# Four-layer model: attention, state-space scan, ternary and expert feed-forward

A Trainium2 kernel in Tile, and a series of changes to it. Each change is traced through the code, then its result is given.

The kernel carries sixteen 128-row token tiles `xs`, two sequences of 1024 tokens, through four layers: two attention layers, a state-space scan with a ternary feed-forward, and attention with a two-of-sixteen expert layer. Large weights are loaded from the sync queue into the seven slots of pool `ring`, tag `w`, and a slot changes hands when the last reader of its tile is done. TensorE writes PSUM tiles of short-lived pools, and the Vector and Scalar engines evacuate them, with GpSimd doing masks, gating products and the row scatter to `sent`. Tile derives the semaphores from the reads and writes of each tile, while `tc.keep_in_program_order` holds the wrapped matmuls and transposes to the order of the code.

## The inputs

The reference program's inputs, by name, type and shape:

~~~text
L0_attn_x: float32 [2, 1024, 256]
L0_attn_Wq: float32 [256, 256]
L0_attn_Wk: float32 [256, 256]
L0_attn_Wv: float32 [256, 256]
L0_attn_Wo: float32 [256, 256]
L0_ffn_w_gate_up: float32 [2048, 256]
L0_ffn_w_down: float32 [256, 1024]
L1_attn_Wq: float32 [2048, 256]
L1_attn_Wk: float32 [512, 256]
L1_attn_Wv: float32 [512, 256]
L1_attn_Wo: float32 [256, 2048]
L1_attn_Wkc: float32 [32, 128]
L1_attn_Wgslc: float32 [16, 256]
L1_attn_Wgswa: float32 [16, 256]
L1_ffn_w_gate: float32 [1024, 256]
L1_ffn_w_up: float32 [1024, 256]
L1_ffn_w_down: float32 [256, 1024]
L2_attn_W_in: float32 [256, 4640]
L2_attn_b_in: float32 [4640]
L2_attn_conv_w: float32 [2560, 4]
L2_attn_conv_b: float32 [2560]
L2_attn_A_log: float32 [32]
L2_attn_D_param: float32 [32]
L2_attn_dt_bias: float32 [32]
L2_attn_norm_w: float32 [2048]
L2_attn_W_out: float32 [2048, 256]
L2_attn_b_out: float32 [256]
L2_attn_mup_vector: float32 [4640]
L2_ffn_w1: float32 [704, 256]
L2_ffn_w2: float32 [704, 256]
L2_ffn_w3: float32 [256, 704]
L3_attn_Ws: float32 [256, 32]
L3_attn_Wa: float32 [256, 32]
L3_attn_Wo: float32 [256, 256]
L3_attn_bo: float32 [256]
L3_ffn_router_w: float32 [256, 16]
L3_ffn_W1: float32 [16, 256, 512]
L3_ffn_W2: float32 [16, 512, 256]
~~~

## The kernel

This version passes the check below. Parts that the changes do not touch are left out, as marked.

~~~python
import math
from contextlib import ExitStack
import concourse.bass as bass
import concourse.tile as tile
from concourse import mybir
from concourse._compat import with_exitstack
F32, I32, U32 = mybir.dt.float32, mybir.dt.int32, mybir.dt.uint32
AF = mybir.ActivationFunctionType
ALU = mybir.AluOpType
AX = mybir.AxisListType
PSUM = bass.MemoryType.PSUM
P = 128
B, T, D = 2, 1024, 256
NT = B * T // P
NB = B * T // 512
TPB = 4
QT = T // P
NSLOT = 47
EPS = 1e-5
NEG = -1e30
C_ID, C_NEG, C_GT, C_LE, C_ONE, C_SEL = 0, 128, 256, 384, 512, 640
C_COLS = 776
@with_exitstack
def kernel_body(ctx: ExitStack, tc: tile.TileContext, a: dict, out: bass.AP):
    nc = tc.nc
    V, S, G, PE = nc.vector, nc.scalar, nc.gpsimd, nc.tensor
    keep = ctx.enter_context(tc.tile_pool(name="keep", bufs=1))
    ring = ctx.enter_context(tc.tile_pool(name="ring", bufs=7))
    dram = ctx.enter_context(tc.tile_pool(name="dram", bufs=1, space=bass.MemoryType.DRAM))
    def load(dst, src):
        nc.sync.dma_start(out=dst, in_=src)
    def slot(name):
        return ring.tile([P, 2048], F32, tag="w", name=name)
    def part(t, at, k, m):
        return t[:, at : at + k * m].rearrange("p (k m) -> p k m", k=k)
    def rows(src):
        return src.rearrange("(k p) m -> p k m", p=P)
    def kept(name, shape):
        return keep.tile(shape, F32, tag=name, name=name)
# ... lines 40 to 53 left out
    sent = dram.tile([NSLOT * P, D], F32, tag="sent", name="sent")
    done = dram.tile([NSLOT * P, D], F32, tag="done", name="done")
    eps_t = kept("eps", [P, 1])
    V.memset(eps_t, EPS)
    def norm(pool, psum, layer, xn_bufs):
        xns, xnT = [], []
        for blk in range(NB):
            mv = pool.tile([P, TPB, 2], F32, tag="mv", name=f"mv{layer}_{blk}", bufs=2)
            for t in range(TPB):
                st = pool.tile([P, 6], F32, tag="st", name=f"st{layer}_{blk}_{t}", bufs=2)
                V.bn_stats(st, xs[blk * TPB + t])
                V.bn_aggr(mv[:, t, :], st)
            sd = pool.tile([P, TPB], F32, tag="sd", name=f"sd{layer}_{blk}", bufs=2)
            S.activation(sd, mv[:, :, 1], AF.Sqrt, bias=eps_t)
            rs = pool.tile([P, TPB], F32, tag="rs", name=f"rs{layer}_{blk}", bufs=2)
            V.reciprocal(rs, sd)
            for t in range(TPB):
                i = blk * TPB + t
                xn = pool.tile([P, D], F32, tag="xn", name=f"xn{layer}_{i}", bufs=xn_bufs)
# ... lines 73 to 76 left out
            xt = keep.tile([P, 2, 512], F32, tag=f"xnT{blk}", name=f"xnT{layer}_{blk}")
            for k in range(2):
                pt = psum.tile([P, TPB, P], F32, tag="A", name=f"ln_ps{layer}_{blk}_{k}")
# ... lines 80 to 84 left out
    def tok(xnT, i, k):
        return xnT[i // TPB][:, k, (i % TPB) * P : (i % TPB + 1) * P]
    def mm(out_, lhsT, rhs, first, last):
        PE.matmul(out_, lhsT=lhsT, rhs=rhs, start=first, stop=last)
    def add_to_x(i, ps):
        V.tensor_tensor(xs[i], ps, xs[i], ALU.add)
    def psum_pool(name):
        return tc.tile_pool(name=name, bufs=2, space=PSUM, reuse_waits="tile")
    def work_pool(name):
        return tc.tile_pool(name=name, bufs=2, reuse_waits="tile")
    turn = [0]
    def evacuate(dst, src):
        turn[0] += 1
        if turn[0] % 2:
# ... lines 99 to 101 left out
    def softmax(pool, sc, n, pr, total, name):
        V.tensor_tensor(sc[:, n - P : n], sc[:, n - P : n], negmask, ALU.add)
        nmax = pool.tile([P, 1], F32, tag="nmax", name=f"nmax{name}", bufs=4)
        V.tensor_reduce(nmax, sc[:, :n], axis=AX.X, op=ALU.max, negate=True)
        S.activation(pr, sc[:, :n], AF.Exp, bias=nmax, accum_out=total)
    def ffn(pool, psum, xnT, layer, nh, gate_w, up_w, down_w, func):
        for blk in range(NB):
            hs = []
            for h, n in enumerate(nh):
                gp = psum.tile([P, 512], F32, tag="A", name=f"g{layer}_{blk}_{h}")
                up = psum.tile([P, 512], F32, tag="S", name=f"u{layer}_{blk}_{h}")
# ... lines 113 to 116 left out
                sg = pool.tile([P, 512], F32, tag="sg", name=f"sg{layer}_{blk}_{h}", bufs=3)
                S.activation(sg[:n], gp[:n], func)
                hT = pool.tile([P, 512], F32, tag="hT", name=f"hT{layer}_{blk}_{h}", bufs=12)
                V.tensor_tensor(hT[:n], up[:n], sg[:n], ALU.mult)
                hs.append(hT)
            for t in range(TPB):
                op = psum.tile([P, D], F32, tag="O", name=f"d{layer}_{blk}_{t}")
# ... lines 124 to 149 left out
    with work_pool("l0") as pool, tc.tile_pool(
        name="l0_ps", bufs=1, space=PSUM, reuse_waits="tile"
    ) as psum:
        tabs = pool.tile([P, 2, T], F32, tag="tabs", name="tabs0", bufs=1)
# ... lines 154 to 159 left out
        turned = [
            [dram.tile([2 * P, T], F32, tag=f"{what}{b}", name=f"{what}{b}") for what in ("qd", "kd")]
            for b in range(B)
        ]
        nms = [pool.tile([P, 4, 4, 32], F32, tag=f"nm{n}", name=f"nm0_{n}", bufs=1) for n in range(2)]
        for nm in nms:
            G.memset(nm, 0.0)
        acc = psum.tile([P, 2, 256], F32, tag="O", name="acc0")
        def banks(of, n_, name):
            return [of.tile([P, 512], F32, tag=f"{name}{n}", name=f"{name}{n}") for n in range(n_)]
        m0 = banks(psum, 1, "m0_")[0]
        free = [m0]
        def pe(out_, lhsT, rhs, first, last):
            tc.keep_in_program_order(PE.matmul(out_, lhsT=lhsT, rhs=rhs, start=first, stop=last))
        def pe_t(out_, in_):
            tc.keep_in_program_order(PE.transpose(out_, in_, ident))
        def bank():
            free.append(free.pop(0))
            return free[-1]
        def rotary(b, w_, c):
# ... lines 180 to 186 left out
            rot = pool.tile([P, 2, 256], F32, tag="rot", name=f"rot{w_}{b}_{c}", bufs=3)
            t2 = pool.tile([P, 2, 256], F32, tag="t2", name=f"t2{w_}{b}_{c}")
# ... lines 189 to 196 left out
        def fetch(b, g):
            both = []
            for w_ in range(2):
                t_ = pool.tile([P, T], F32, tag="qk", name=f"qk{b}_{g}_{w_}", bufs=8)
# ... lines 201 to 205 left out
        def values(b, j):
            vp = bank().rearrange("p (t d) -> p t d", t=2)
            for t in range(2):
                for k in range(2):
                    pe(vp[:, t], tok(xnT, b * QT + 2 * j + t, k), wv0[:, k, :], k == 0, k == 1)
            for t in range(2):
                v = pool.tile([P, 16 * 17 + 15], F32, tag="v", name=f"v0_{b}_{2 * j + t}", bufs=10)
                G.memset(v, 1.0)
                S.copy(
                    v[:, :272].rearrange("p (h c) -> p h c", c=17)[:, :, 1:],
                    vp[:, t].rearrange("p (h c) -> p h c", c=16),
                )
                vs[b, 2 * j + t] = v
        def maxima(mx, b, g, qt, c, w):
# ... lines 220 to 232 left out
            else:
                m2 = pool.tile([P, 4, 1], F32, tag="m2", name=f"m2{b}{g}{qt}{c}", bufs=4)
# ... lines 235 to 242 left out
        def scores(sc, b, pair, jp, qc, kb):
            at = max(kb - 2 * qc, 0) * P
            w = 256 - at
            q0 = 256 * qc + at
            for gi in range(2):
                q, k = qk[b, 2 * pair + gi]
                for jj in range(2):
                    r = slice(32 * (2 * jp + jj), 32 * (2 * jp + jj) + 32)
                    pe(sc[:, jj, gi, :w], k[r, kb * P : (kb + 1) * P], q[r, q0 : q0 + w], True, True)
            pT = pool.tile([P, 2, 2, 256], F32, tag="pT", name=f"pT{b}_{pair}_{jp}_{qc}_{kb}", bufs=3)
            S.activation(pT[:, :, :, :w], sc[:, :, :, :w], AF.Exp, scale=0.25)
            if kb >= 2 * qc:
                pm = pT.rearrange("p j g q -> p (j g) q")[:, :, :P]
                G.affine_select(
                    pm, pm, pattern=[[0, 4], [1, P]],
                    compare_op=ALU.is_ge, fill=0.0, base=0, channel_multiplier=-1,
                )
            return pT
# ... lines 261 to 271 left out
        def keep_sums(b, pair, jp, qc, kb):
            if kb == 2 * qc + 1:
                if qc == 0:
                    os_[b, pair, jp] = pool.tile([P, T], F32, tag="o", name=f"oT{b}_{pair}_{jp}", bufs=4)
                S.copy(os_[b, pair, jp][:, 256 * qc : 256 * qc + 256], acc[:, qc % 2, :])
        def divide(b, pair, jp, h):
# ... lines 278 to 282 left out
            rc = pool.tile([P, 16], F32, tag="rc", name=f"rc0_{n_}")
            V.reciprocal(rc, ot.rearrange("p t (s r) -> p (t s) r", r=32)[:, :, 0])
            rx = pool.tile([P, 16, 32], F32, tag="t2", name=f"rx0_{n_}")
# ... lines 286 to 300 left out
        def hidden(blk, h):
# ... lines 302 to 307 left out
            th = pool.tile([P, 256], F32, tag="th", name=f"th{blk}_{h}")
            S.activation(th, ps[:, 0], AF.Tanh, scale=0.5)
            V.scalar_tensor_tensor(th, th, 1.0, ps[:, 0], op0=ALU.add, op1=ALU.mult)
            hT = pool.tile([P, 256], F32, tag="hT", name=f"hT{blk}_{h}", bufs=10)
            V.tensor_tensor(hT, ps[:, 1], th, ALU.mult)
            hid[blk, h] = hT
        def down(blk, t):
            op = bank()[:, :D]
            def some(h0):
                for h in range(h0, h0 + 4):
                    pe(op, hid[blk, h][:, t * P : (t + 1) * P], dn0[:, h, :], h == 0, h == 7)
                if h0 == 0:
                    return 1.7, lambda: some(4)
                add_to_x(2 * blk + t, op)
            return some(0)
# ... lines 323 to 363 left out
        LEAD, PER = 30, 40
        waiting = [None]
        def round_(n, mx, sc):
            m = n - LEAD
# ... lines 368 to 401 left out
        def phase(name):
            return tc.tile_pool(name=name, bufs=1, space=PSUM, reuse_waits="tile")
# ... lines 404 to 407 left out
        with phase("l0_max") as xp:
            mx = xp.tile([P, 4, 512], F32, tag="X", name="mx0")
# ... lines 410 to 416 left out
            with phase("l0_sc") as yp:
                sc = yp.tile([P, 2, 2, 256], F32, tag="Y", name="sc0")
# ... lines 419 to 435 left out
    with work_pool("l1n") as pool, psum_pool("l1n_ps") as psum:
        none = pool.tile([P, D], F32, tag="none", name="none", bufs=1)
# ... lines 438 to 444 left out
    with work_pool("l1") as pool, tc.tile_pool(
        name="l1_ps", bufs=1, space=PSUM, reuse_waits="tile"
    ) as psum:
        tabs = pool.tile([P, 2, T], F32, tag="tabs", name="tabs1", bufs=1)
        load(tabs, a["L1_rope"])
        gu1, dn1 = load_swiglu(a["L1_gu"], a["L1_dn"], 1)
        def pe(out_, lhsT, rhs, first, last):
            tc.keep_in_program_order(PE.matmul(out_, lhsT=lhsT, rhs=rhs, start=first, stop=last))
        def pe_t(out_, in_):
            tc.keep_in_program_order(PE.transpose(out_, in_, ident))
        m1 = psum.tile([P, 512], F32, tag="M", name="m1")
        free = [m1]
        def bank():
            free.append(free.pop(0))
            return free[-1]
        gate = pool.tile([P, NT, 16], F32, tag="gate", name="gate1", bufs=1)
        def gates1():
# ... lines 462 to 465 left out
            sg = pool.tile([P, NT, 32], F32, tag="t2", name="sg1")
            S.activation(sg, gp, AF.Sigmoid)
            V.tensor_tensor(gate, sg[:, :, :16], sg[:, :, 16:], ALU.add)
        def rope(dst, ps, cols, name):
            V.tensor_tensor(dst, ps, tabs[:, 0, cols], ALU.mult)
            t2 = pool.tile([P, 512], F32, tag="t2", name=f"t2{name}")
# ... lines 472 to 476 left out
        def key(b, g, h):
            if (b, g) not in kTs:
                kTs[b, g] = pool.tile([P, T], F32, tag="k1", name=f"kT1_{b}_{g}")
# ... lines 480 to 484 left out
        def query(b, g, j, h):
            if (b, g, j) not in qTs:
                qTs[b, g, j] = pool.tile([P, T], F32, tag="q1", name=f"qT1_{b}_{g}_{j}", bufs=8)
# ... lines 488 to 493 left out
        def value(b, g, h):
            if (b, g) not in vgs:
                vgs[b, g] = pool.tile([P, QT, P], F32, tag="v1", name=f"v1_{b}_{g}")
# ... lines 497 to 507 left out
        def phase(name):
            return tc.tile_pool(name=name, bufs=1, space=PSUM, reuse_waits="tile")
        with phase("l1_open") as some:
            free[1:] = [some.tile([P, 512], F32, tag=f"o{n}", name=f"o1_{n}") for n in range(6)]
# ... lines 512 to 515 left out
        with phase("l1_main") as main:
            def scores(b, g, qt, j):
                n = (qt + 1) * P
                i = b * QT + qt
                nm = f"1_{b}_{g}_{qt}_{j}"
                sc = main.tile([P, T], F32, tag="S", name=f"sc{nm}", bufs=2)
                for c in range(0, n, 512):
                    cols = slice(c, min(c + 512, n))
                    pe(sc[:, cols], qTs[b, g, j][:, qt * P : n], kTs[b, g][:, cols], True, True)
                long = n > 512
                pr = pool.tile([P, 512 * (1 + long)], F32, tag=f"pr{long}", name=f"pr{nm}", bufs=7)
                total = pool.tile([P, 1], F32, tag="total", name=f"total{nm}", bufs=4)
                softmax(pool, sc, n, pr[:, :n], total, nm)
                r = pool.tile([P, 1], F32, tag="r", name=f"r{nm}", bufs=4)
                V.reciprocal(r, total)
                G.tensor_scalar(
                    pr[:, :n], pr[:, :n], r, gate[:, i, 4 * g + j : 4 * g + j + 1],
                    op0=ALU.mult, op1=ALU.mult,
                )
                return pr
            def outputs(b, g, qt, prs):
                nm = f"1_{b}_{g}_{qt}"
                made = {}
                def turn(kb):
                    tp = main.tile([P, 4, P], F32, tag="T", name=f"tp{nm}_{kb}", bufs=2)
                    for j in range(4):
                        pe_t(tp[:, j, :], prs[j][:, kb * P : (kb + 1) * P])
                    made[kb] = pool.tile([P, 4, P], F32, tag="pT1", name=f"pT{nm}_{kb}", bufs=3)
                    with tc.high_priority():
                        (V.tensor_copy if kb % 2 else S.copy)(made[kb], tp)
                def product(kb):
                    if kb == 0:
                        made["op"] = main.tile([P, 4, P], F32, tag="O", name=f"op{nm}")
                    op = made["op"]
                    pe(
                        op.rearrange("p j q -> p (j q)"), vgs[b, g][:, kb, :],
                        made[kb].rearrange("p j q -> p (j q)"), kb == 0, kb == qt,
                    )
                    if kb == qt:
                        oT = pool.tile([P, 4, P], F32, tag="oT1", name=f"oT{nm}")
                        with tc.high_priority():
                            S.copy(oT, op)
                        soon.append((1.75, lambda: project(oT)))
                def project(oT):
                    yp = bank()[:, :D]
                    for j in range(4):
                        h = 4 * g + j
                        pe(yp, oT[:, j, :], w1o[h // 8][:, h % 8, :], j == 0, j == 3)
                    add_to_x(b * QT + qt, yp)
                pieces = [(0.44, lambda: turn(0))]
                for kb in range(qt + 1):
                    if kb < qt:
                        pieces.append((0.44, lambda kb=kb: turn(kb + 1)))
                    pieces.append((0.86, lambda kb=kb: product(kb)))
                return pieces
            early, late, soon, fills = {}, {}, [], []
            UNIT, owed, since, u = 3.5, 0.0, 0.0, 0
            def unit(make):
                nonlocal owed, since
                for _, work in early.pop(u, []):
                    work()
                took, pr = make()
                took += sum(cost for cost, _ in late.get(u, []))
                fills[0:0] = soon
                soon.clear()
                owed += UNIT - took
                since += took
                if fills and owed > 0 and since > 2.2:
                    cost, work = fills.pop(0)
                    owed -= cost
                    since = 0.0
                    work()
                for _, work in late.pop(u, []):
                    work()
                return pr
            for n, (b, g) in enumerate(groups):
                due = [(1.75, work) for work in projections(*groups[n + 1])] if n + 1 < len(groups) else []
                fills += due
                for qt in (7, 0, 6, 1, 5, 2, 4, 3):
# ... lines 595 to 607 left out
                    for piece in pieces:
                        late[min(at + int(used / share), at + 3)].append(piece)
                        used += piece[0]
                while due and due[-1] in fills:
                    fills.pop(0)[1]()
            while early or late or soon or fills:
                unit(lambda: (2.5, None))
                u += 1
    tc.no_sync_barrier()
    w2z = [slot(f"w2z{k}") for k in range(2)]
    w2x = [slot(f"w2x{k}") for k in range(2)]
    w2s = slot("w2r")
    w2r, rest2 = part(w2s, 0, 2, 544), w2s[:, 1088:]
    w2o = [part(slot(f"w2o{k}"), 0, 8, D) for k in range(2)]
    for k in range(2):
        load(w2x[k], a["L2_win"][k * P : (k + 1) * P, 2048:4096])
    load(w2r, rows(a["L2_win"][:, 4096:4640]))
    for k in range(2):
        load(w2z[k], a["L2_win"][k * P : (k + 1) * P, 0:2048])
    for k in range(2):
        load(w2o[k], rows(a["L2_wout"][k * 1024 : (k + 1) * 1024, :]))
    pf = rest2[:, 0 : 172]
    load(pf, a["L2_pf"])
    b_f, mup_f = pf[:, 0:36], pf[:, 36:72]
# ... lines 632 to 643 left out
    with work_pool("l2") as pool, tc.tile_pool(
        name="l2_ps", bufs=2, space=PSUM, reuse_waits="tile"
    ) as psum:
# ... lines 647 to 658 left out
        for f in range(16):
            w = w2o[f // 8][:, f % 8, :]
            S.activation(w, w, AF.Copy, scale=nw[:, f : f + 1])
        def pe(out_, lhsT, rhs, first, last):
            tc.keep_in_program_order(PE.matmul(out_, lhsT=lhsT, rhs=rhs, start=first, stop=last))
        def pe_t(out_, in_):
# ... lines 665 to 667 left out
        def small(tag, blk, shape=(P, 2, 32), bufs=1):
            return pool.tile(list(shape), F32, tag=tag, name=f"{tag}_{blk}", bufs=bufs)
        def bank(tag, shape, name, bufs=2):
            return psum.tile(shape, F32, tag=tag, name=name, bufs=bufs)
        hist = pool.tile([P, 20, 3], F32, tag="hist", name="hist", bufs=1)
        state = pool.tile([P, 2, 4, 64], F32, tag="state", name="state", bufs=1)
        N2, PB = 8, 4
        quads, bcs, dts, gates = {}, {}, {}, {}
        def tokens(blk):
            c = 256 * (blk % 2)
            return xnT[blk // 2], slice(c, c + 256)
# ... lines 679 to 717 left out
        def project(blk, f):
            xb, cols = tokens(blk)
            if f >= 16:
                if f == 16:
                    bcs[blk] = pool.tile([P, 4, 256], F32, tag="bc", name=f"bc_{blk}")
                dst = bcs[blk][:, f - 16 : f - 14, :]
            else:
                q, half = (f % 8) // 2, f // 8
                if half == 0:
                    quads[blk, q] = pool.tile([P, 4, 256], F32, tag="xx", name=f"xx_{blk}_{q}", bufs=11)
# ... lines 728 to 734 left out
            xp = pool.tile([P, 2, 259], F32, tag="xp", name=f"xp{blk}_{f}")
# ... lines 736 to 757 left out
        def silu(t_):
            tf = t_.rearrange("p f t -> p (f t)")
            act(tf, tf, AF.Silu)
        made = {}
        def prepare(blk, t, hs, fill, now):
# ... lines 763 to 769 left out
            def decay(q, a):
                g = q + 4 * a
                dm = pool.tile([P, 4, P], F32, tag="dm", name=f"dm{nm}_{g}")
# ... lines 773 to 778 left out
                ml = pool.tile([P, 4, P], F32, tag="ml", name=f"ml{nm}_{g}", bufs=6)
                act(ml, lp, AF.Exp)
                c["ml"][q, a] = ml
            def times_dt(q):
# ... lines 783 to 785 left out
                xd = pool.tile([P, 8, 64], F32, tag="xd", name=f"xd{nm}_{q}", bufs=3)
# ... lines 787 to 793 left out
            def from_start(a):
                dAx = pool.tile([P, 4, 4, 32], F32, tag="dAx", name=f"dAx{nm}_{a}")
# ... lines 796 to 800 left out
                cd = pool.tile([P, 4, P], F32, tag="cd", name=f"cd{nm}_{a}", bufs=3)
                act(cd, rp, AF.Exp)
                if a == 0:
                    c["carry"] = pool.tile([P, 2, 4], F32, tag="carry", name=f"carry{nm}")
# ... lines 805 to 809 left out
            def to_end():
                ep = bank("S", [P, 32], f"ep{nm}")
                pe(ep, gt, dAc, True, True)
                de = pool.tile([P, 32], F32, tag="de", name=f"de{nm}")
# ... lines 814 to 817 left out
                bt = pool.tile([P, 2, P], F32, tag="bt", name=f"bt{nm}")
# ... lines 819 to 852 left out
        def scan(blk, t, hs):
# ... lines 854 to 859 left out
            if not last:
                for q in qs:
                    xe = pool.tile([P, 8, 64], F32, tag="xe", name=f"xe{nm}_{q}")
# ... lines 863 to 878 left out
            if not first:
                for a in range(2):
                    for j in range(0, 4, 2):
                        for jj in (j, j + 1):
                            for n, q in enumerate(qs):
                                r = slice(32 * q, 32 * q + 32)
                                pe(
                                    dst(n, a, jj), state[r, a, jj, :], c["cd"][a][r, jj, :], False,
                                    a == 1 and jj >= 2,
                                )
            for n, q in enumerate(qs):
                for a in range(2):
                    for f in range(2):
                        y, g = quads[blk, q][:, 2 * a + f, ct], 2 * q + 8 * a + f
                        with tc.high_priority():
                            V.scalar_tensor_tensor(
                                y, y, Dp[:, g : g + 1], yps[n][:, a, f], op0=ALU.mult, op1=ALU.add
                            )
            if not last:
                if hs == 0:
                    c["sp"] = bank("T", [P, 2, 256], f"sp{nm}", bufs=1)
                for a in range(2):
                    for q in qs:
                        r = slice(32 * q, 32 * q + 32)
                        pe(
                            c["sp"][r, a, :], c["bt"][:, a, r],
                            c["xe", q][:, 4 * a : 4 * a + 4, :].rearrange("p h c -> p (h c)"), True, True,
                        )
                if hs == 1:
                    sf = state.rearrange("p a h c -> p (a h) c")
                    V.tensor_tensor(
                        sf, sf,
                        c["carry"].rearrange("p a j -> p (a j)").unsqueeze(2).to_broadcast([P, 8, 64]), ALU.mult,
                    )
                    V.tensor_tensor(sf, c["sp"].rearrange("p a (h c) -> p (a h) c", h=4), sf, ALU.add)
        def gate(blk, f):
            xb, cols = tokens(blk)
            q, half = (f % 8) // 2, f // 8
            y = quads[blk, q][:, 2 * half : 2 * half + 2, :]
            zp = bank("A", [P, 2, 256], f"zp{blk}_{f}")
            for n in range(2):
                for k in range(2):
                    pe(zp[:, n], w2z[k][:, (f + n) * P : (f + n + 1) * P], xb[:, k, cols], k == 0, k == 1)
            zs = pool.tile([P, 2, 256], F32, tag="zs", name=f"zs{blk}_{f}", bufs=3)
            for n in range(2):
                g = f + n
                act(zs[:, n], zp[:, n], AF.Silu, bias=bm[:, g : g + 1], scale=mup_f[:, g : g + 1])
            G.tensor_tensor(y, y, zs, ALU.mult)
            gates[blk, f] = zs, y
# ... lines 928 to 939 left out
        def sums(blk):
            qs = pool.tile([8, 256], F32, tag="qs", name=f"qs_{blk}", bufs=1)
            V.tensor_copy(qs, gates[blk][0:8, :])
            gates[blk] = qs
        def scales(blk):
# ... lines 945 to 949 left out
            rs = pool.tile([P, 2, 8], F32, tag="rs2", name=f"rs2_{blk}")
# ... lines 951 to 953 left out
        def output(blk, t, gs):
# ... lines 955 to 962 left out
            for n, g in enumerate(gs):
                x = xs[2 * blk + t]
                with tc.high_priority():
                    V.scalar_tensor_tensor(
                        x, op[:, n], gates[blk][:, t, g : g + 1], x, op0=ALU.mult, op1=ALU.add
                    )
        V.memset(hist, 0.0)
        V.memset(state, 0.0)
        xorder = [2 * q + 8 * half for q in range(4) for half in range(2)]
        steps2(0)
# ... lines 973 to 975 left out
        for q in range(4):
            silu(quads[0, q])
        prepare(0, 0, 0, lambda: None, lambda: None)
        for blk in range(N2 + 1):
            for i in range(4):
                t, hs = i // 2, i % 2
                work = []
                nxt, prv = blk + 1, blk - 1
                old = prv >= 0
                def outputs(t):
                    return [lambda t=t, q=q: output(prv, t, (q, q + 4)) for q in range(4)]
                if i == 0 and 0 < blk < N2:
                    work += [lambda: silu(quads[blk, 2]), lambda: silu(quads[blk, 3])]
                new = []
                if nxt < N2:
                    pairs = ([16, 18], xorder[0:2], xorder[2:5], xorder[5:8])[i]
                    new = [lambda f=f: project(nxt, f) for f in pairs]
                other = []
                if old and i < 2:
                    for n in range(4 * i, 4 * i + 4):
                        def gated(n=n):
                            gate(prv, xorder[n])
                            if n:
                                square(prv, xorder[n - 1])
# ... lines 1000 to 1042 left out
    tc.no_sync_barrier()
    def pe(out_, lhsT, rhs, first, last):
        tc.keep_in_program_order(PE.matmul(out_, lhsT=lhsT, rhs=rhs, start=first, stop=last))
    def pe_t(out_, in_):
        tc.keep_in_program_order(PE.transpose(out_, in_, ident))
    osrc = out.rearrange("b (i p) d -> (b i) p d", p=P)
    with work_pool("l3") as pool, tc.tile_pool(
        name="l3_ps", bufs=2, space=PSUM, reuse_waits="tile"
    ) as shared:
        def bank(name):
            return shared.tile([P, 512], F32, tag="M", name=name)
        def one(tag, shape, dt=F32):
            return pool.tile(shape, dt, tag=tag, name=tag, bufs=1)
# ... lines 1056 to 1073 left out
        def normalise(blk):
            mv = pool.tile([P, TPB, 2], F32, tag="mv", name=f"mv3_{blk}")
            for t in range(TPB):
                st = pool.tile([P, 6], F32, tag="st", name=f"st3_{blk}_{t}")
                V.bn_stats(st, xs[blk * TPB + t])
                V.bn_aggr(mv[:, t, :], st)
            sd = pool.tile([P, TPB], F32, tag="sd", name=f"sd3_{blk}")
            S.activation(sd, mv[:, :, 1], AF.Sqrt, bias=eps_t)
            rs = pool.tile([P, TPB], F32, tag="rs", name=f"rs3_{blk}")
            V.reciprocal(rs, sd)
            for t in range(TPB):
                i = blk * TPB + t
                xns[i] = one(f"xn{i}", [P, D])
                (G if t % 2 else V).tensor_scalar(
                    xns[i], xs[i], mv[:, t, 0:1], rs[:, t : t + 1], op0=ALU.subtract, op1=ALU.mult
                )
            for t in range(TPB):
                i = blk * TPB + t
                G.tensor_tensor(xs[i], xs[i], bo3, ALU.add)
        def turned(blk, k):
            if k == 0:
                xnT3[blk] = keep.tile([P, 2, 512], F32, tag=f"xnT{blk}", name=f"xnT3_{blk}")
            pt = bank(f"ln3_{blk}_{k}")
            for t in range(TPB):
                pe_t(pt[:, t * P : (t + 1) * P], xns[blk * TPB + t][:, k * P : (k + 1) * P])
            S.copy(xnT3[blk][:, k, :], pt)
        idx = eidx.unsqueeze(1).to_broadcast([P, TPB, 16])
        def route(blk):
            rp = bank(f"rt{blk}")[:, : TPB * 16].rearrange("p (t e) -> p t e", t=TPB)
# ... lines 1103 to 1105 left out
            lg = pool.tile([P, TPB, 16], F32, tag="lg", name=f"lg{blk}")
            V.tensor_copy(lg, rp)
            for r in range(2):
# ... lines 1109 to 1111 left out
                at = pool.tile([P, TPB, 16], F32, tag="at", name=f"at{blk}_{r}")
                V.tensor_tensor(at, lg, wide, ALU.is_equal)
                V.tensor_tensor(at, at, idx, ALU.mult)
                fi = pool.tile([P, TPB], F32, tag="fi", name=f"fi{blk}_{r}")
# ... lines 1116 to 1122 left out
        def count(blk):
            cols = slice(blk * 8, blk * 8 + 8)
            hm = hot[:, cols, :]
            cp = bank(f"cnt{blk}")[:, :256].rearrange("p (w j e) -> p w j e", w=2, j=8)
            for w_, by in enumerate((ones, le)):
                pe(cp[:, w_].rearrange("p j e -> p (j e)"), by, hm.rearrange("p j e -> p (j e)"), True, True)
            for j in range(8):
                at = blk * 8 + j
                V.tensor_tensor(acc[:, at + 1, :], cp[:, 0, j], acc[:, at, :], ALU.add)
            place = pool.tile([P, 8, 16], F32, tag="place", name=f"place{blk}")
            V.tensor_tensor(place, cp[:, 1], acc[:, cols, :], ALU.add)
            V.tensor_tensor(place, place, hm, ALU.mult)
            V.tensor_reduce(posl[:, cols], place, axis=AX.X, op=ALU.add)
        posi = one("posi", [P, 32], U32)
        whoi = one("whoi", [P, NSLOT], I32)
        def places():
            ends = [one(f"ends{n}", [P, 8 + 16]) for n in range(2)]
            for n in range(2):
                V.memset(ends[n], 0.0)
            more = one("more", [P, 16, 16])
            V.tensor_tensor(
                more, acc[:, 32, :].unsqueeze(2).to_broadcast([P, 16, 16]),
                steps[:, 0:16].unsqueeze(1).to_broadcast([P, 16, 16]), ALU.is_gt,
            )
            nsl = one("nsl", [P, 16])
            V.tensor_reduce(nsl, more, axis=AX.X, op=ALU.add)
            V.tensor_copy(ends[0][:, 8:24], nsl)
            for n, by in enumerate((1, 2, 4, 8)):
                V.tensor_tensor(
                    ends[(n + 1) % 2][:, 8:24], ends[n % 2][:, 8:24], ends[n % 2][:, 8 - by : 24 - by],
                    ALU.add,
                )
            end = ends[0][:, 8:24]
            base = one("base", [P, 16])
            V.tensor_tensor(base, end, nsl, ALU.subtract)
            V.tensor_scalar(base, base, 128.0, -1.0, op0=ALU.mult, op1=ALU.add)
            first = one("first", [P, 32, 16])
            V.tensor_tensor(first, hot, base.unsqueeze(1).to_broadcast([P, 32, 16]), ALU.mult)
            pos = one("pos", [P, 32])
            V.tensor_reduce(pos, first, axis=AX.X, op=ALU.add)
            V.tensor_tensor(pos, pos, posl, ALU.add)
            V.tensor_copy(posi, pos)
            past = one("past", [P, NSLOT, 16])
            V.tensor_tensor(
                past, steps[:, 16:].unsqueeze(2).to_broadcast([P, NSLOT, 16]),
                end.unsqueeze(1).to_broadcast([P, NSLOT, 16]), ALU.is_ge,
            )
            who = one("who", [P, NSLOT])
            V.tensor_reduce(who, past, axis=AX.X, op=ALU.add)
            V.tensor_scalar_min(who, who, 15.0)
            V.tensor_copy(whoi, who)
        def send():
            for i in range(NT):
                for r in range(2):
                    j = column(r, i)
                    it = G.indirect_dma_start(
                        out=sent, out_offset=bass.IndirectOffsetOnAxis(ap=posi[:, j : j + 1], axis=0),
                        in_=xns[i], in_offset=None, bounds_check=NSLOT * P - 1, oob_is_err=False,
                    )
                    tc.declare_no_dep(it.ins, group="sends", reason="rows of different places")
                    tc.add_to_no_dep_group("sends", it.ins)
        def shares():
            p2 = one("p2", [P, NT])
            V.tensor_tensor(p2, tops[:, 1], tops[:, 0], ALU.subtract)
            S.activation(p2, p2, AF.Exp)
            p1 = one("p1", [P, NT])
            V.tensor_scalar_add(p1, p2, 1.0)
            V.reciprocal(p1, p1)
            V.tensor_tensor(p2, p2, p1, ALU.mult)
            return p1, p2
        def state_action(b, h):
            cols = slice(h * 512, (h + 1) * 512)
            pp = bank(f"sa{b}_{h}")
            for k in range(2):
                pe(pp[:64], w3sa[:, k, :], xnT3[2 * b + h][:, k, :], k == 0, k == 1)
            S.activation(sTs[b][0:32, cols], pp[0:32], AF.Copy, scale=1.0 / math.sqrt(32.0))
            S.copy(aTs[b][0:32, cols], pp[32:64])
        xws = {}
        def values(i, by=None):
            vp = bank(f"xw{i}")[:, :D]
            for k in range(2):
                pe(vp, tok(xnT3, i, k), w3o[:, k, :], k == 0, k == 1)
            xws[i] = pool.tile([P, D], F32, tag=f"xw{i % QT}", name=f"xw{i}", bufs=1)
            (by or evacuate)(xws[i], vp)
        def attend(b, ps, wp, qts):
            prs, ahead = {}, list(qts)
            def scores():
                qt = ahead.pop(0)
                n, i = (qt + 1) * P, b * QT + qt
                sc = ps.tile([P, T], F32, tag="S", name=f"sc3_{i}")
                for c in range(0, n, 512):
                    cols = slice(c, min(c + 512, n))
                    pe(sc[:, cols], sTs[b][:, qt * P : n], aTs[b][:, cols], True, True)
                pr = wp.tile([P, T], F32, tag="pr3", name=f"pr3_{i}", bufs=3)
                total = wp.tile([P, 1], F32, tag="total3", name=f"total3_{i}", bufs=4)
                softmax(wp, sc, n, pr[:, :n], total, f"3_{i}")
                r = wp.tile([P, 1], F32, tag="r3", name=f"r3_{i}", bufs=4)
                V.reciprocal(r, total)
                prs[qt] = pr, r
            scores()
            yield
            scores()
            yield
            for qt in qts:
                i = b * QT + qt
                pr, r = prs.pop(qt)
                made = {}
                def turn(c):
                    m = min(4, qt + 1 - c)
                    tp = ps.tile([P, 4, P], F32, tag="T", name=f"tp3_{i}_{c}")
                    for kb in range(m):
                        pe_t(tp[:, kb, :], pr[:, (c + kb) * P : (c + kb + 1) * P])
                    made[c] = wp.tile([P, 4, P], F32, tag="pT3", name=f"pT3_{i}_{c}", bufs=3)
                    with tc.high_priority():
                        evacuate(made[c][:, :m, :], tp[:, :m, :])
                turn(0)
                yield
                if ahead:
                    scores()
                    yield
                op = bank(f"op3_{i}")[:, :D]
                for c in range(0, qt + 1, 4):
                    if c + 4 <= qt:
                        turn(c + 4)
                        yield
                    for kb in range(c, min(c + 4, qt + 1)):
                        pe(op, made[c][:, kb - c, :], xws[b * QT + kb], kb == 0, kb == qt)
                    yield
                V.scalar_tensor_tensor(xs[i], op, r, xs[i], op0=ALU.mult, op1=ALU.add)
                yield i
        with work_pool("ffn2") as fp, tc.tile_pool(
            name="ffn2_ps", bufs=2, space=PSUM, reuse_waits="tile"
        ) as psum:
            tern = {}
            for name, shape in (("w1", (P, 2, 704)), ("w2", (P, 2, 704)), ("w3", (P, 6, D))):
                p_, k, m = shape
                wt = part(slot(f"q{name}"), 0, k, m)
                if name == "w3":
                    G.memset(wt[64:P, 5, :], 0.0)
                    load(wt[:, 0:5, :], rows(a["L2_w3"][0:640, :]))
                    load(wt[0:64, 5, :], a["L2_w3"][640:704, :])
                else:
                    load(wt, rows(a[f"L2_{name}"]))
                ab = fp.tile([P, 1], F32, tag="ab", name=f"ab{name}")
                V.tensor_reduce(ab, wt, axis=AX.XY, op=ALU.add, apply_absolute_value=True)
                tp = psum.tile([P, 1], F32, tag="O", name=f"abp{name}")
                mm(tp, ones, ab, True, True)
                th = fp.tile([P, 2], F32, tag="th", name=f"th{name}")
                V.tensor_scalar(th[:, 0:1], tp, 1.0 / (704 * 256), 1e-8, op0=ALU.mult, op1=ALU.add)
                V.tensor_scalar_mul(th[:, 1:2], th[:, 0:1], -0.5)
                V.tensor_scalar_mul(th[:, 0:1], th[:, 0:1], 0.5)
                wf = wt.rearrange("p k m -> p (k m)")
                low = fp.tile([P, k * m], F32, tag="low", name=f"low{name}")
                V.tensor_scalar(low, wf, th[:, 1:2], None, op0=ALU.is_lt)
                V.scalar_tensor_tensor(wf, wf, th[:, 0:1], low, op0=ALU.is_gt, op1=ALU.subtract)
                tern[name] = wt
            load(w3sa, rows(a["L3_wsa"]))
            load(w3o, rows(a["L3_wo"]))
            load(wr, rows(a["L3_router"]))
            load(bo3, a["L3_bo"].partition_broadcast(P))
            load(eidx, a["eidx"].partition_broadcast(P))
            load(steps, a["steps"].partition_broadcast(P))
            nh = [P] * 5 + [64]
            hs = {}
            def gated(blk, h):
                n, hc = nh[h], slice(h * P, h * P + nh[h])
                gp = psum.tile([P, 512], F32, tag="G", name=f"g2_{blk}_{h}")
                up = psum.tile([P, 512], F32, tag="U", name=f"u2_{blk}_{h}")
                for ps, w in ((gp, tern["w1"]), (up, tern["w2"])):
                    for k in range(2):
                        pe(ps[:n], w[:, k, hc], xnT[blk][:, k, :], k == 0, k == 1)
                sg = fp.tile([P, 512], F32, tag="sg", name=f"sg2_{blk}_{h}", bufs=3)
                S.activation(sg[:n], gp[:n], AF.Sigmoid)
                hs[blk, h] = fp.tile([P, 512], F32, tag="hT", name=f"hT2_{blk}_{h}", bufs=13)
                V.tensor_tensor(hs[blk, h][:n], up[:n], sg[:n], ALU.mult)
            def down(blk, t):
                op = psum.tile([P, D], F32, tag="O", name=f"d2_{blk}_{t}")
                for h, n in enumerate(nh):
                    pe(op, hs[blk, h][:n, t * P : (t + 1) * P], tern["w3"][:n, h, :], h == 0, h == 5)
                add_to_x(blk * TPB + t, op)
            beside = []
            for blk in range(NB):
                for h in range(6):
                    gated(blk, h)
                    if h == 0 and blk:
                        for t in range(TPB):
                            down(blk - 1, t)
                        normalise(blk - 1)
                        beside = [
                            lambda k=k, blk=blk: turned(blk - 1, k) for k in range(2)
                        ] + [lambda blk=blk: route(blk - 1), lambda blk=blk: count(blk - 1)]
                    elif h > 1 and beside:
                        beside.pop(0)()
            last = NB - 1
            for h in range(2):
                state_action(0, h)
            for t in range(TPB):
                down(last, t)
            normalise(last)
            for i in range(4):
                values(i, S.copy)
            for k in range(2):
                turned(last, k)
            for i in (4, 5):
                values(i, S.copy)
            route(last)
            for i in (6, 7):
                values(i, S.copy)
        with work_pool("l3w") as wp:
            with tc.tile_pool(name="at0_ps", bufs=2, space=PSUM, reuse_waits="tile") as psum:
                first = attend(0, psum, wp, range(QT))
                for _ in range(5):
                    next(first)
                count(last)
                places()
                send()
                for _ in first:
                    pass
                p1, p2 = shares()
                for h in range(2):
                    state_action(1, h)
                for i in range(QT, NT):
                    values(i)
                for _ in attend(1, psum, wp, range(5)):
                    pass
            with tc.tile_pool(name="moe_ps", bufs=2, space=PSUM, reuse_waits="tile") as psum:
                w1s, w2s, xgTs, ehs = {}, {}, {}, {}
                def fetch(s):
                    ex = nc.sync.value_load(whoi[0:1, s : s + 1], min_val=0, max_val=15)
                    we = slot(f"we{s}")
                    w1s[s], w2s[s] = part(we, 0, 2, 512), part(we, 1024, 4, D)
                    load(w1s[s], a["L3_W1"][bass.ds(ex, 1)].rearrange("e (k p) m -> p (e k) m", p=P))
                    load(w2s[s], a["L3_W2"][bass.ds(ex, 1)].rearrange("e (k p) m -> p (e k) m", p=P))
                def tokens(s):
                    xg = wp.tile([P, D], F32, tag="xg", name=f"xg{s}", bufs=4)
                    load(xg, sent[s * P : (s + 1) * P, :])
                    tp = psum.tile([P, 2, P], F32, tag="X", name=f"xgp{s}")
                    for k in range(2):
                        pe_t(tp[:, k, :], xg[:, k * P : (k + 1) * P])
                    xgTs[s] = wp.tile([P, 2, P], F32, tag="xgT", name=f"xgT{s}", bufs=3)
                    V.tensor_copy(xgTs[s], tp)
                def up(s):
                    hp = psum.tile([P, 4, P], F32, tag="H", name=f"hp{s}")
# ... lines 1366 to 1368 left out
                    ehs[s] = wp.tile([P, 4, P], F32, tag="eh", name=f"eh{s}", bufs=3)
                    S.activation(ehs[s], hp, AF.Silu)
                def back(s):
                    op = psum.tile([P, D], F32, tag="E", name=f"eo{s}")
                    for h in range(4):
                        pe(op, ehs[s][:, h, :], w2s[s][:, h, :], h == 0, h == 3)
                    y = wp.tile([P, D], F32, tag="ey", name=f"ey{s}", bufs=4)
# ... lines 1376 to 1385 left out
            with tc.tile_pool(name="at1_ps", bufs=2, space=PSUM, reuse_waits="tile") as psum:
                def collect(i):
                    for r, pr_ in enumerate((p1, p2)):
                        y = wp.tile([P, D], F32, tag="back", name=f"back{i}_{r}", bufs=8)
# ... lines 1390 to 1434 left out
    def halves(w):
        return w.reshape(16, 2, 8, D).transpose(1, 2, 0, 3).reshape(256, D).T
# ... lines 1437 to 1483 left out
def kernel(**inputs):
# ... lines 1485 to 1488 left out
    for name, v in _laid_out(inputs).items():
        arrays[f"in_{name}"] = v
        args[name] = nc.dram_tensor(
            f"in_{name}", v.shape, mybir.dt.from_np(v.dtype), kind="ExternalInput"
        ).ap()
    out = nc.dram_tensor("out_0", (B, T, D), F32, kind="ExternalOutput").ap()
# ... lines 1495 to 1498 left out
~~~

## The check

Each version is built for the chip and then run in the instruction-level simulator with its race detector on. The run must end, and the outputs must be finite and agree with the reference within bounds. A version can fail by a data race (a PSUM bank conflict among them), a semaphore race, a deadlock, NaN or inf, wrong values, a read of memory that it has not written, or a refusal by the build. The simulator fills memory that was never written with NaN and refuses most reads of bytes that still belong to an earlier tile. Tile gives a tile its slot at its first write; tiles of one tag take their slots in the order in which the code first writes them, while other ready work may be reordered; a deadlock over slots is found when the kernel is built.

## Change 1, to the kernel above

This one passes the check and is taken as given; some later changes start from it.

~~~diff
--- before.py
+++ after.py
@@ -976,10 +976,50 @@
         for q in range(4):
             silu(quads[0, q])
         prepare(0, 0, 0, lambda: None, lambda: None)
+        tern = {}
+        shapes = {"w1": (2, 704), "w2": (2, 704), "w3": (6, D)}
+        ab, th = rest2[:, 696:699], rest2[:, 700:706].rearrange("p (w n) -> p w n", w=2)
+        def fetch_ternary(*names):
+            for name in names:
+                k, m = shapes[name]
+                wt = part(slot(f"q{name}"), 0, k, m)
+                if name == "w3":
+                    G.memset(wt[64:P, 5, :], 0.0)
+                    load(wt[:, 0:5, :], rows(a["L2_w3"][0:640, :]))
+                    load(wt[0:64, 5, :], a["L2_w3"][640:704, :])
+                else:
+                    load(wt, rows(a[f"L2_{name}"]))
+                tern[name] = wt
+        def sizes(n):
+            V.tensor_reduce(
+                ab[:, n : n + 1], tern[f"w{n + 1}"], axis=AX.XY, op=ALU.add, apply_absolute_value=True
+            )
+        def thresholds(ns, tp):
+            pe(tp, ones, ab[:, ns], True, True)
+            V.tensor_scalar(th[:, 0, ns], tp, 1.0 / (704 * 256), 1e-8, op0=ALU.mult, op1=ALU.add)
+            V.tensor_scalar_mul(th[:, 1, ns], th[:, 0, ns], -0.5)
+            V.tensor_scalar_mul(th[:, 0, ns], th[:, 0, ns], 0.5)
+        def ternary(pool, n):
+            wf = tern[f"w{n + 1}"].rearrange("p k m -> p (k m)")
+            low = pool.tile([P, 1536], F32, tag="low", name=f"low{n}", bufs=1)[:, : wf.shape[1]]
+            V.tensor_scalar(low, wf, th[:, 1, n : n + 1], None, op0=ALU.is_lt)
+            V.scalar_tensor_tensor(wf, wf, th[:, 0, n : n + 1], low, op0=ALU.is_gt, op1=ALU.subtract)
         for blk in range(N2 + 1):
             for i in range(4):
                 t, hs = i // 2, i % 2
                 work = []
+                if blk == N2 - 1:
+                    if i == 0:
+                        fetch_ternary("w1", "w2")
+                    elif i > 1:
+                        sizes(i - 2)
+                if blk == N2:
+                    if i == 0:
+                        thresholds(slice(0, 2), bank("A", [P, 2], "abp"))
+                    if i < 2:
+                        ternary(pool, i)
+                    if i == 2:
+                        fetch_ternary("w3")
                 nxt, prv = blk + 1, blk - 1
                 old = prv >= 0
                 def outputs(t):
@@ -1253,29 +1293,6 @@
         with work_pool("ffn2") as fp, tc.tile_pool(
             name="ffn2_ps", bufs=2, space=PSUM, reuse_waits="tile"
         ) as psum:
-            tern = {}
-            for name, shape in (("w1", (P, 2, 704)), ("w2", (P, 2, 704)), ("w3", (P, 6, D))):
-                p_, k, m = shape
-                wt = part(slot(f"q{name}"), 0, k, m)
-                if name == "w3":
-                    G.memset(wt[64:P, 5, :], 0.0)
-                    load(wt[:, 0:5, :], rows(a["L2_w3"][0:640, :]))
-                    load(wt[0:64, 5, :], a["L2_w3"][640:704, :])
-                else:
-                    load(wt, rows(a[f"L2_{name}"]))
-                ab = fp.tile([P, 1], F32, tag="ab", name=f"ab{name}")
-                V.tensor_reduce(ab, wt, axis=AX.XY, op=ALU.add, apply_absolute_value=True)
-                tp = psum.tile([P, 1], F32, tag="O", name=f"abp{name}")
-                mm(tp, ones, ab, True, True)
-                th = fp.tile([P, 2], F32, tag="th", name=f"th{name}")
-                V.tensor_scalar(th[:, 0:1], tp, 1.0 / (704 * 256), 1e-8, op0=ALU.mult, op1=ALU.add)
-                V.tensor_scalar_mul(th[:, 1:2], th[:, 0:1], -0.5)
-                V.tensor_scalar_mul(th[:, 0:1], th[:, 0:1], 0.5)
-                wf = wt.rearrange("p k m -> p (k m)")
-                low = fp.tile([P, k * m], F32, tag="low", name=f"low{name}")
-                V.tensor_scalar(low, wf, th[:, 1:2], None, op0=ALU.is_lt)
-                V.scalar_tensor_tensor(wf, wf, th[:, 0:1], low, op0=ALU.is_gt, op1=ALU.subtract)
-                tern[name] = wt
             load(w3sa, rows(a["L3_wsa"]))
             load(w3o, rows(a["L3_wo"]))
             load(wr, rows(a["L3_router"]))
@@ -1300,7 +1317,11 @@
                 for h, n in enumerate(nh):
                     pe(op, hs[blk, h][:n, t * P : (t + 1) * P], tern["w3"][:n, h, :], h == 0, h == 5)
                 add_to_x(blk * TPB + t, op)
-            beside = []
+            def last_ternary():
+                sizes(2)
+                thresholds(slice(2, 3), psum.tile([P, 1], F32, tag="O", name="abp3"))
+                ternary(fp, 2)
+            beside = [last_ternary]
             for blk in range(NB):
                 for h in range(6):
                     gated(blk, h)
~~~

## Change 2, to the kernel above

~~~diff
--- before.py
+++ after.py
@@ -1084,7 +1084,7 @@
             for t in range(TPB):
                 i = blk * TPB + t
                 xns[i] = one(f"xn{i}", [P, D])
-                (G if t % 2 else V).tensor_scalar(
+                (G if t % 2 and blk < NB - 1 else V).tensor_scalar(
                     xns[i], xs[i], mv[:, t, 0:1], rs[:, t : t + 1], op0=ALU.subtract, op1=ALU.mult
                 )
             for t in range(TPB):
@@ -1163,9 +1163,11 @@
             V.tensor_tensor(pos, pos, posl, ALU.add)
             V.tensor_copy(posi, pos)
             past = one("past", [P, NSLOT, 16])
-            V.tensor_tensor(
-                past, steps[:, 16:].unsqueeze(2).to_broadcast([P, NSLOT, 16]),
-                end.unsqueeze(1).to_broadcast([P, NSLOT, 16]), ALU.is_ge,
+            tc.keep_in_program_order(
+                V.tensor_tensor(
+                    past, steps[:, 16:].unsqueeze(2).to_broadcast([P, NSLOT, 16]),
+                    end.unsqueeze(1).to_broadcast([P, NSLOT, 16]), ALU.is_ge,
+                )
             )
             who = one("who", [P, NSLOT])
             V.tensor_reduce(who, past, axis=AX.X, op=ALU.add)
~~~

The change computes all of the last block's `xns` tiles on the Vector engine and wraps the `past` comparison in `keep_in_program_order`. Two things are to be checked: whether each read of `xs[i]` for `xns[i]` completes before GpSimd adds `bo3` to `xs[i]`, and whether `past` depends on nothing that must come after it in the kept program order.

`normalise(blk)` issues four `tensor_scalar` calls that read `xs[i]` into `xns[i]`, and after them four calls `G.tensor_tensor(xs[i], xs[i], bo3, ALU.add)`. With `NB` = 4 the new condition alters only `blk` = 3, `t` = 1 and 3, so `xns[13]` and `xns[15]` move from GpSimd to Vector with the same operands and operators. Engines synchronise only through semaphores, as the Trainium skill states under "Trainium Architecture — The Big Picture". Tile tracks this write-after-read on `xs[i]` and emits the semaphore, so each add waits for its read.

`past` reads `steps[:, 16:]` and `end`. `steps` is loaded in `ffn2`. `end` is `ends[0][:, 8:24]`, summed from `nsl`, which comes from `acc[:, 32, :]`; `count(last)` writes that row with `at` = 31. All of these stand before `past` in the code.

The tile is the only one of tag `past`, so it waits for no earlier tile of that tag. The kept matmuls after it, from the rest of `first`, feed none of its inputs. Every edge that the wrapper adds points forward, and `cp` of `count(last)` takes a bank that the `S.copy` of `xw6` or `xw7` frees, so no circle forms.

Verdict: it passes the check.

Result: the version passed the check.

## Change 3, on top of change 1

~~~diff
--- before.py
+++ after.py
@@ -978,10 +978,10 @@
         prepare(0, 0, 0, lambda: None, lambda: None)
         tern = {}
         shapes = {"w1": (2, 704), "w2": (2, 704), "w3": (6, D)}
-        ab, th = rest2[:, 696:699], rest2[:, 700:706].rearrange("p (w n) -> p w n", w=2)
-        def fetch_ternary(*names):
-            for name in names:
-                k, m = shapes[name]
+        ab = pool.tile([P, 3], F32, tag="ab", name="ab", bufs=1)
+        th = pool.tile([P, 2, 3], F32, tag="th", name="th", bufs=1)
+        def fetch_ternary():
+            for n, (name, (k, m)) in enumerate(shapes.items()):
                 wt = part(slot(f"q{name}"), 0, k, m)
                 if name == "w3":
                     G.memset(wt[64:P, 5, :], 0.0)
@@ -994,12 +994,13 @@
             V.tensor_reduce(
                 ab[:, n : n + 1], tern[f"w{n + 1}"], axis=AX.XY, op=ALU.add, apply_absolute_value=True
             )
-        def thresholds(ns, tp):
-            pe(tp, ones, ab[:, ns], True, True)
-            V.tensor_scalar(th[:, 0, ns], tp, 1.0 / (704 * 256), 1e-8, op0=ALU.mult, op1=ALU.add)
-            V.tensor_scalar_mul(th[:, 1, ns], th[:, 0, ns], -0.5)
-            V.tensor_scalar_mul(th[:, 0, ns], th[:, 0, ns], 0.5)
-        def ternary(pool, n):
+        def thresholds():
+            tp = bank("A", [P, 3], "abp")
+            pe(tp, ones, ab, True, True)
+            V.tensor_scalar(th[:, 0], tp, 1.0 / (704 * 256), 1e-8, op0=ALU.mult, op1=ALU.add)
+            V.tensor_scalar_mul(th[:, 1], th[:, 0], -0.5)
+            V.tensor_scalar_mul(th[:, 0], th[:, 0], 0.5)
+        def ternary(n):
             wf = tern[f"w{n + 1}"].rearrange("p k m -> p (k m)")
             low = pool.tile([P, 1536], F32, tag="low", name=f"low{n}", bufs=1)[:, : wf.shape[1]]
             V.tensor_scalar(low, wf, th[:, 1, n : n + 1], None, op0=ALU.is_lt)
@@ -1010,16 +1011,14 @@
                 work = []
                 if blk == N2 - 1:
                     if i == 0:
-                        fetch_ternary("w1", "w2")
-                    elif i > 1:
-                        sizes(i - 2)
+                        fetch_ternary()
+                    else:
+                        sizes(i - 1)
                 if blk == N2:
                     if i == 0:
-                        thresholds(slice(0, 2), bank("A", [P, 2], "abp"))
-                    if i < 2:
-                        ternary(pool, i)
-                    if i == 2:
-                        fetch_ternary("w3")
+                        thresholds()
+                    if i < 3:
+                        ternary(i)
                 nxt, prv = blk + 1, blk - 1
                 old = prv >= 0
                 def outputs(t):
@@ -1317,11 +1316,7 @@
                 for h, n in enumerate(nh):
                     pe(op, hs[blk, h][:n, t * P : (t + 1) * P], tern["w3"][:n, h, :], h == 0, h == 5)
                 add_to_x(blk * TPB + t, op)
-            def last_ternary():
-                sizes(2)
-                thresholds(slice(2, 3), psum.tile([P, 1], F32, tag="O", name="abp3"))
-                ternary(fp, 2)
-            beside = [last_ternary]
+            beside = []
             for blk in range(NB):
                 for h in range(6):
                     gated(blk, h)
~~~

The change fetches all three ternary weights at block `N2 - 1`, finishes their thresholding inside `l2`, and moves `ab` and `th` from `rest2` into `pool` tiles. Two things are to be checked: whether `qw3` gets a `ring` slot without waiting on matmuls that program order puts behind `thresholds`, and whether the columns of `ab` are all written before the `thresholds` matmul reads them.

At `blk` = 7, `i` = 0, `fetch_ternary()` writes `qw1`, `qw2` and `qw3` under tag `w`, `bufs=7`. The layer already holds two `w2x`, one `w2r`, two `w2z` and two `w2o` tiles. `if nxt < N2:` makes `blk` = 6 the last trip that calls `project`, so the two `w2x` slots pass to `qw1` and `qw2`. The other five are still needed at `blk` = 8: there `gate` for block 7 reads `w2z[k]` and `mup_f`, a view of the tile named `w2r`, and `output` applies the `w2o` weights. Two and five make seven, so `G.memset(wt[64:P, 5, :], 0.0)`, the first write of `qw3`, waits.

`sizes(0)`, `sizes(1)` and `sizes(2)` fill the three columns of `ab` at `i` = 1, 2 and 3, ahead of `thresholds()` at `blk` = 8, `i` = 0. That order is right, but `sizes(2)` reads `qw3`.

So `pe(tp, ones, ab, True, True)` waits for `sizes(2)`, which waits for `qw3`, which waits for a slot. A slot comes only after block 7's `gate` matmuls, and `pe` keeps those behind the `thresholds` matmul. The circle is closed.

Verdict: it deadlocks.

Result: the version deadlocked.

~~~text
DeadlockException: Deadlock detected!
Tile qw3_18044 (needed by I-18045, InstMemset from kernel.py::987) is waiting for a slot of tag 'w' of pool 'ring' (bufs=7); all of that tag's slots are held by qw1_18040, qw2_18042, w2o0_11299, w2o1_11300, w2r_11298, w2z0_11294, w2z1_11295.
If the tiles on a line above must be live at the same time, raise bufs= for their tag or give some of them another tag.
  line 1511, in kernel: with tile.TileContext(nc) as tc:
~~~

## Change 4, on top of change 1

~~~diff
--- before.py
+++ after.py
@@ -614,8 +614,8 @@
                 unit(lambda: (2.5, None))
                 u += 1
     tc.no_sync_barrier()
+    w2x = [slot(f"w2x{k}") for k in range(2)]
     w2z = [slot(f"w2z{k}") for k in range(2)]
-    w2x = [slot(f"w2x{k}") for k in range(2)]
     w2s = slot("w2r")
     w2r, rest2 = part(w2s, 0, 2, 544), w2s[:, 1088:]
     w2o = [part(slot(f"w2o{k}"), 0, 8, D) for k in range(2)]
@@ -1124,7 +1124,7 @@
             for t in range(TPB):
                 i = blk * TPB + t
                 xns[i] = one(f"xn{i}", [P, D])
-                (G if t % 2 else V).tensor_scalar(
+                (G if t % 2 and blk < NB - 1 else V).tensor_scalar(
                     xns[i], xs[i], mv[:, t, 0:1], rs[:, t : t + 1], op0=ALU.subtract, op1=ALU.mult
                 )
             for t in range(TPB):
@@ -1203,9 +1203,11 @@
             V.tensor_tensor(pos, pos, posl, ALU.add)
             V.tensor_copy(posi, pos)
             past = one("past", [P, NSLOT, 16])
-            V.tensor_tensor(
-                past, steps[:, 16:].unsqueeze(2).to_broadcast([P, NSLOT, 16]),
-                end.unsqueeze(1).to_broadcast([P, NSLOT, 16]), ALU.is_ge,
+            tc.keep_in_program_order(
+                V.tensor_tensor(
+                    past, steps[:, 16:].unsqueeze(2).to_broadcast([P, NSLOT, 16]),
+                    end.unsqueeze(1).to_broadcast([P, NSLOT, 16]), ALU.is_ge,
+                )
             )
             who = one("who", [P, NSLOT])
             V.tensor_reduce(who, past, axis=AX.X, op=ALU.add)
~~~

The change swaps the `slot` calls of `w2x` and `w2z`, computes all of the last block's `xns` tiles on the Vector engine, and wraps the `past` comparison in `keep_in_program_order`. Two things are to be checked: whether `qw1` and `qw2` take `ring` slots whose last readers precede the `thresholds` matmul, and whether `past` depends on nothing that must come after it in the kept program order.

The swap changes only which `slot` call comes first, and a tile takes its slot at its first write. The `load` lines still write `w2x`, `w2r`, `w2z`, `w2o`, filling seven slots. `qw1` and `qw2` are first written at `blk` = 7, `i` = 0. `project`, which makes the x columns from the weights that `w2x` holds, is last called at `blk` = 6, because of `if nxt < N2:`. Its matmuls precede the `thresholds` matmul at `blk` = 8, `i` = 0, so both slots come free in time. `qw3` is asked for only at `blk` = 8, `i` = 2, after block 7's eight `gate` calls, the last to read `w2z`.

`past` takes `steps`, loaded in `ffn2`, and `end`, which `places()` derives from `acc[:, 32, :]`; `count(last)` writes that row just before. Nothing later in the code feeds either, and tag `past` has one tile, so the wrapper adds no backward wait.

`xns[13]` and `xns[15]` now come from Vector. Tile orders each read of `xs[i]` ahead of the GpSimd add of `bo3`, and each write ahead of the transposes and sends that read `xns[i]`.

Verdict: it passes the check.

Result: the version passed the check.
